# A change to a kernel

A Trainium2 kernel in raw Bass. Each change is traced through the code before it is run; then its result is given, and at the end why.

## The inputs

From the reference program:

~~~python
kernel_name = 'mk_hybrid_d1_jaxref_r8_5f1b7d'
~~~

The reference program's inputs, by name, type and shape:

~~~text
L0_attn_a_x: float32 [8, 512, 128]
L0_attn_a_w_qkv: float32 [128, 384]
L0_attn_a_b_qkv: float32 [384]
L0_attn_a_w_out: float32 [128, 128]
L0_attn_a_b_out: float32 [128]
L0_attn_a_ln_g: float32 [128]
L0_attn_a_ln_b: float32 [128]
L0_attn_b_Wq: float32 [128, 128]
L0_attn_b_Wk: float32 [128, 128]
L0_attn_b_Wv: float32 [128, 128]
L0_attn_b_Wo: float32 [128, 128]
L0_ffn_Wr: float32 [8, 128]
L0_ffn_br: float32 [8]
L0_ffn_W1: float32 [8, 512, 128]
L0_ffn_b1: float32 [8, 512]
L0_ffn_W2: float32 [8, 128, 512]
L0_ffn_b2: float32 [8, 128]
L0_ffn_ln_w: float32 [128]
L0_ffn_ln_b: float32 [128]
~~~

## The kernel

This version passes the check below. Parts that the changes do not touch are left out, as marked.

~~~python
from contextlib import ExitStack
import concourse.bass as bass
import concourse.mybir as mybir
from concourse.alu_op_type import AluOpType as ALU
F32 = mybir.dt.float32
F32R = mybir.dt.float32r
BF16 = mybir.dt.bfloat16
U32 = mybir.dt.uint32
ACT = mybir.ActivationFunctionType
AX = mybir.AxisListType
P = 128
B, L, D = 8, 512, 128
T = L // P
NH, HD = 16, 8
HS = 32
NG = NH // 4
E, F = 8, 512
FT = F // P
J = E * FT
# ... lines 20 to 31 left out
def build(nc, x, out, w):
    ctx = ExitStack()
    with ctx:
        def sb(name, shape, dt=F32):
            return ctx.enter_context(nc.sbuf_tensor(name, shape, dt))
        S = {}
        def sem(name, per):
            S[name] = ctx.enter_context(nc.semaphore(name))
            PER[name] = per
        def wait(eng, name, n, k):
            v = at(name, n, k)
            if not isinstance(v, int) or v > 0:
                eng.wait_ge(S[name], v)
# ... lines 45 to 47 left out
        head_mask = sb("head_mask", [P, P])
# ... lines 49 to 56 left out
        pick = sb("pick", [2 * E, E, P], F32R)
# ... lines 58 to 60 left out
        b2 = sb("b2", [2 * E, D])
        wsh, wsl = sb("wsh", [P, 2, NG * P], F32R), sb("wsl", [P, 2, NG * P], F32R)
        wvh, wvl = sb("wvh", [P, D], F32R), sb("wvl", [P, D], F32R)
        wo = sb("wo", [P, D])
        wqkv = sb("wqkv", [P, 3 * D])
        wout = sb("wout", [P, D])
        wrh, wrl = sb("wrh", [P, E], F32R), sb("wrl", [P, E], F32R)
        bkv = sb("bkv", [P, 2 * D])
        bout = sb("bout", [P, D])
        lnw, lnb = sb("lnw", [P, D]), sb("lnb", [P, D])
        br = sb("br", [P, E])
        cols = sb("cols", [P, 3])
        x0, xa, nrm = sb("x0", [P, T, D]), sb("xa", [P, T, D]), sb("nrm", [P, T, D])
        x1, x2, x3 = sb("x1", [P, T, D]), sb("x2", [P, T, D]), sb("x3", [P, T, D])
        h = [sb("h1", [P, T, D]), sb("h3", [P, T, D])]
        z = sb("z", [P, T, D])
        hh = [sb("hh0", [P, L], F32R), sb("hh1", [P, L], F32R)]
        hl = [sb("hl0", [P, L], F32R), sb("hl1", [P, L], F32R)]
        xnT = sb("xnT", [P, L])
        qT = sb("qT", [P, L])
        kv = sb("kv", [P, T, 2 * D])
        sm = sb("sm", [P, P])
        smx = sb("smx", [P, 4])
        cwT = [sb("cwT0", [2 * E, L], F32R), sb("cwT1", [2 * E, L], F32R)]
        mix = sb("mix", [P, E, L])
# ... lines 86 to 92 left out
        stack = [[parts[:, (2 * g + s) * L:(2 * g + s + 1) * L] for s in range(2)] for g in range(NG)]
        stack_low = [parts[:, (8 + s) * L:(9 + s) * L] for s in range(2)]
        V = sb("V", [P, T, NH, HS])
        hmax = sb("hmax", [P, NG, 4, T])
# ... lines 97 to 100 left out
        o = sb("o", [P, T, D])
        LNS = ["la", "lb", "l1", "l2", "l3", "z1", "z2"]
# ... lines 103 to 113 left out
        bank = [ctx.enter_context(nc.psum_tensor(f"bank{k}", [P, L], F32)) for k in range(8)]
        PV, MISC = bank[6], bank[7]
# ... lines 116 to 119 left out
        sem("x_loaded", 16)
# ... lines 121 to 135 left out
        sem("weighted_done", E)
# ... lines 137 to 141 left out
            sem(f"x{2 * int(s) - 1}_biased", 1)
        for t in "123":
            sem(f"t{t}_turned", 1)
            sem(f"t{t}_high", 1)
            sem(f"t{t}_low", 1)
        for r in "12":
            sem(f"r{r}_logits", 1)
            sem(f"r{r}_pick", 10)
            sem(f"r{r}_ratio", 1)
            sem(f"r{r}_share", 9)
# ... lines 152 to 158 stand in the diff
        sem("kv_done", 2)
        sem("kv_biased", 2)
        sem("q_done", 1)
        sem("q_biased", 1)
        sem("ktv_done", 1)
        sem("ktv_max", 2)
        sem("ktv_exp", 1)
        sem("ktv_soft", 2)
        sem("lin_mixed", 1)
        sem("lin_copied", 1)
        sem("lin_out", 1)
        sem("x1_done", 1)
        sem("stack_mm", 2 * NG)
        sem("stack_low", 2 * NG)
        sem("stack_done", 2 * NG)
# ... lines 174 to 177 left out
        sem("max_spread", 2 * NG)
        sem("max_turned", NG)
        sem("max_in_q", NG)
        sem("pair_mm", 3 * NH)
        sem("exp_done", 3 * NH)
        sem("pv_done", NG)
        sem("pv_copied", NG)
        sem("pv_turned", NG)
        sem("inv_done", NG)
        sem("o_normed", NG)
# ... lines 188 to 190 left out
        sem("x3_done", 1)
# ... lines 192 to 201 left out
        def _(sp):
            def load(name, dst, src):
                sp.dma_start(dst, src).then_inc(S["ld_" + name], 16)
            sp.dma_start(x0[:, :, :], x_tiles[0]).then_inc(S["x_loaded"], 16)
# ... lines 206 to 208 left out
            load("bq", cols[:, 2:3], w["bqkv"][0:D].rearrange("(p a) -> p a", a=1))
            load("bkv", bkv[:, :], w["bqkv"][D:3 * D].partition_broadcast(P))
            load("bout", bout[:, :], w["bout"].partition_broadcast(P))
            load("wout", wout[:, :], w["wout"])
            load("w1", mix[:, :, :], w["w1"].rearrange("p (e n) -> p e n", e=E))
# ... lines 214 to 225 left out
            def body(i, second, more):
                if more:
                    wait(sp, "x1_done", i, 1)
                    sp.dma_start(x0[:, :, :], x_tiles[i + 1]).then_inc(S["x_loaded"], 16)
                if second:
# ... lines 231 to 235 left out
        def _(gp):
            consts = [0]
            def const(ins):
                ins.then_inc(S["pool_const"], 1)
# ... lines 240 to 246 left out
            const(nc.gpsimd.memset(head_mask[:, :], 0.0))
            hm = head_mask[:, :].rearrange("p (h e) -> p h e", e=HD)
# ... lines 249 to 268 left out
            for half in range(2):
                pk = (xnT, qT)[half]
# ... lines 271 to 277 left out
            def rstd(k, n, eps):
# ... lines 279 to 281 left out
                nc.gpsimd.tensor_scalar(ve[:, :], mv[:, :, 1], eps, None, ALU.add).then_inc(S[k + "_vareps"], 1)
# ... lines 283 to 287 left out
            def moe_sum(n, e):
                wait(gp, "weighted_done", n, e + 1)
                if e > 1:
                    wait(gp, "summed", n, e - 1)
                nc.gpsimd.tensor_tensor(acc[:, :], acc[:, :], weighted[e % 2], ALU.add).then_inc(S["summed"], 1)
            def bias_x(s, xt, n):
                k = ("l1", "l3")[s]
                wait(gp, k + "_normed", n, T)
                nc.gpsimd.tensor_tensor(xt[:, :, :], xt[:, :, :], lnb[:, None, :].to_broadcast([P, T, D]),
                                        ALU.add).then_inc(S[f"x{2 * s + 1}_biased"], 1)
            def linear_1(n):
                rstd("la", n, 1e-5)
                wait(gp, "la_normed", n, T)
                nc.gpsimd.tensor_tensor(x0[:, :, :], x0[:, :, :], xa[:, :, :], ALU.add).then_inc(S["x0_sums"], 1)
            def linear_1b(n):
                rstd("lb", n, 1e-5)
                wait(gp, "x0_sums", n, 1)
                nc.gpsimd.tensor_tensor(x0[:, :, :], x0[:, :, :], bout[:, None, :].to_broadcast([P, T, D]),
                                        ALU.add).then_inc(S["x0_sums"], 1)
# ... lines 307 to 309 left out
                router(1, n)
            gp.wait_ge(S["ld_bout"], 16)
            wait(gp, "z_stored", 0, 16)
            linear_1(0)
            linear_1b(0)
            linear_2(0)
            def body(i, second, more):
                if not (isinstance(i, int) and i == B):
                    n1 = 2 * i - 1 if second else 0
                    for e in range(1, E):
# ... lines 320 to 325 stand in the diff
                    rstd("l3", i - 1, 1e-5)
                    bias_x(1, x3, i - 1)
                    router(2, i - 1)
                if second:
                    n2 = 2 * i if not (isinstance(i, int) and i == B) else 2 * i - 1
                    last = isinstance(i, int) and i == B
                    for e in range(1, E):
                        if e == 1 and not last:
                            rstd("z1", i, 1e-12)
                            rstd("l2", i, 1e-5)
                        if e == 2 and more:
                            linear_1(i + 1)
                        if e == 3 and more:
                            linear_1b(i + 1)
                        moe_sum(n2, e)
                    if last:
                        rstd("z2", i - 1, 1e-12)
                        return
                else:
                    rstd("z1", i, 1e-12)
                    rstd("l2", i, 1e-5)
                    linear_1(i + 1)
                    linear_1b(i + 1)
                if second:
                    rstd("z2", i - 1, 1e-12)
                if more:
                    linear_2(i + 1)
            every_iteration(gp, body)
        @block.scalar
        def _(ac):
            def act(out_, in_, fn, name, **kw):
                return nc.scalar.activation(out_, in_, fn, **kw).then_inc(S[name], 1)
            def high_part(t, slot, n):
                wait(ac, f"t{t}_turned", n, 1)
                act(hh[slot][:, :], MISC[:, :], ACT.Copy, f"t{t}_high")
# ... lines 361 to 369 stand in the diff
                nc.scalar.activation(g32[j % RG], bank[j % 4][:, :], ACT.Gelu, bias=b1[:, j:j + 1])
                wait(ac, "down_done", n, j - RG + 1)
                act(gh[j % RG], bank[j % 4][:, :], ACT.Gelu, "gelu_done", bias=b1[:, j:j + 1])
            def moe(n, beside):
# ... lines 374 to 382 stand in the diff
                wait(ac, "ktv_max", n, 2)
                act(sm[:, :], sm[:, :], ACT.Exp, "ktv_exp", bias=smx[:, 0:1], accum_out=smx[:, 1:2])
                wait(ac, "lin_mixed", n, 1)
                act(xnT[:, :], MISC[:, :], ACT.Copy, "lin_copied")
# ... lines 387 to 398 stand in the diff
            def body(i, second, more):
                last = isinstance(i, int) and i == B
# ... lines 401 to 425 stand in the diff
                    if last:
# ... lines 427 to 433 stand in the diff
                    wait(ac, "stack_done", i, u - 1)
                    act(stack_low[u % 2], bank[u % 6][:, :], ACT.Copy, "stack_low", scale=low_rows[:, s:s + 1])
                wait(ac, "v_mm", i, 1)
                act(V[:, :, :, 0:HD], MISC[:, :].rearrange("p (t h d) -> p t h d", t=T, d=HD), ACT.Copy, "v_done")
                if more:
                    linear_2(i + 1)
                for s in range(NH + LAG):
                    if s >= LAG:
                        hd = s - LAG
                        if hd >= RP:
                            wait(ac, "pv_done", i, (hd - RP) // 4 + 1)
                        pr = work[:, (hd % RP) * PW:(hd % RP + 1) * PW]
                        for u, (lo, hi) in enumerate(((0, 512), (512, 1024), (1024, 1280))):
                            wait(ac, "pair_mm", i, 3 * hd + u + 1)
                            act(pr[:, lo:hi], bank[3 + u][:, 0:hi - lo], ACT.Exp, "exp_done", scale=SCALE)
                    if more:
                        if s == 4:
# ... lines 451 to 458 stand in the diff
                        wait(ac, "pv_turned", i, g)
                        act(oT[:, :], PV[:, :], ACT.Copy, "pv_copied")
                wait(ac, "pv_done", i, NG)
                wait(ac, "pv_turned", i, NG - 1)
                act(oT[:, :], PV[:, :], ACT.Copy, "pv_copied")
                wait(ac, "o_turned", i, 1)
                act(oT[:, :], MISC[:, :], ACT.Copy, "o_copied")
            every_iteration(ac, body)
        @block.vector
        def _(ve):
            def stats(k, src, n, ready=None):
                st, mv, _, _ = ln[k]
                for t in range(T):
                    if ready is not None:
                        ready(t)
                    nc.vector.bn_stats(st[:, t, :], src[:, t, :]).then_inc(S[k + "_stats"], 1)
                wait(ve, k + "_stats", n, T)
                settle(ve)
                for t in range(T):
                    nc.vector.bn_aggr(mv[:, t, :], st[:, t, :]).then_inc(S[k + "_moments"], 1)
            def norm(k, dst, src, n):
                st, mv, _, rs = ln[k]
                wait(ve, k + "_rstd", n, 1)
                for t in range(T):
                    nc.vector.tensor_scalar(dst[:, t, :], src[:, t, :], mv[:, t, 0:1], rs[:, t:t + 1],
                                            ALU.subtract, ALU.mult).then_inc(S[k + "_normed"], 1)
# ... lines 485 to 490 left out
            def low_part(t, slot, n):
                wait(ve, f"t{t}_high", n, 1)
                nc.vector.tensor_tensor(hl[slot][:, :], MISC[:, :], hh[slot][:, :].bitcast(F32),
                                        ALU.subtract).then_inc(S[f"t{t}_low"], 1)
            def router_1(r, n):
                k = f"r{r}_pick"
                wait(ve, f"r{r}_logits", n, 1)
                nc.vector.tensor_tensor(lg[:, :, :], MISC[:, 0:T * E].rearrange("p (t e) -> p t e", e=E),
                                        br[:, None, :].to_broadcast([P, T, E]), ALU.add).then_inc(S[k], 1)
# ... lines 500 to 507 left out
            def router_2(r, n):
# ... lines 509 to 512 left out
                nc.vector.tensor_scalar(one_more[:, :], ratio[:, :], 1.0, None, ALU.add).then_inc(S[k], 1)
# ... lines 514 to 522 left out
                                        share[:, :, :, None].to_broadcast([P, T, 2, E]),
                                        ALU.mult).then_inc(S[k], 1)
                wait(ve, k, n, 6)
                nc.vector.tensor_tensor(cw[:, :, :], chosen[:, :, 0, :], chosen[:, :, 1, :], ALU.add).then_inc(S[k], 1)
                wait(ve, k, n, 7)
                nc.vector.tensor_copy(cwp[:, :, 0:E].bitcast(F32R), cw[:, :, :]).then_inc(S[k], 1)
                wait(ve, k, n, 8)
                nc.vector.tensor_tensor(cwp[:, :, E:2 * E], cw[:, :, :], cwp[:, :, 0:E], ALU.subtract).then_inc(S[k], 1)
            def moe_split(n, j):
                wait(ve, "gelu_done", n, j + 1)
# ... lines 533 to 553 stand in the diff
                nc.vector.tensor_tensor(z[:, :, :], MISC[:, :].rearrange("p (t d) -> p t d", t=T), h[s - 1][:, :, :],
                                        ALU.add).then_inc(S[f"z{s}_resid"], 1)
                wait(ve, f"z{s}_resid", n, 1)
                stats(f"z{s}", z, n)
            def end_moe_2(s, n, xin, dst):
                norm(f"z{s}", z, z, n)
                wait(ve, f"z{s}_normed", n, T)
                nc.vector.tensor_tensor(z[:, :, :], z[:, :, :], lnw[:, None, :].to_broadcast([P, T, D]),
                                        ALU.mult).then_inc(S[f"z{s}_affine"], 1)
                wait(ve, f"z{s}_affine", n, 1)
                wait(ve, f"x{2 * s - 1}_biased", n, 1)
                nc.vector.tensor_tensor(dst[:, :, :], z[:, :, :], xin[:, :, :], ALU.add).then_inc(S[f"z{s}_affine"], 1)
            def linear_1a(n):
                wait(ve, "x_loaded", n, 16)
                stats("la", x0, n)
                norm("la", xa, x0, n)
            def linear_1b(n):
                stats("lb", xa, n, lambda t: wait(ve, "la_normed", n, t + 1))
                norm("lb", nrm, xa, n)
# ... lines 573 to 583 stand in the diff
                wait(ve, "ktv_exp", n, 1)
                nc.vector.reciprocal(smx[:, 2:3], smx[:, 1:2]).then_inc(S["ktv_soft"], 1)
                wait(ve, "ktv_soft", n, 1)
                nc.vector.tensor_scalar(sm[:, :], sm[:, :], smx[:, 2:3], None, ALU.mult).then_inc(S["ktv_soft"], 1)
            def linear_2b(n):
                wait(ve, "lin_out", n, 1)
                wait(ve, "x0_sums", n, 2)
                nc.vector.tensor_tensor(x1[:, :, :], MISC[:, :].rearrange("p (t d) -> p t d", t=T), x0[:, :, :],
                                        ALU.add).then_inc(S["x1_done"], 1)
                wait(ve, "x1_done", n, 1)
                stats("l1", x1, n)
            split.n = 0
            ve.wait_ge(S["pool_const"], POOL_CONSTS)
            nc.vector.tensor_copy(pick[:, 0:E // 2, :], xnT[0:2 * E, :].rearrange("p (e n) -> p e n", n=P)).then_inc(S["dve_const"], 1)
            nc.vector.tensor_copy(pick[:, E // 2:E, :], qT[0:2 * E, :].rearrange("p (e n) -> p e n", n=P)).then_inc(S["dve_const"], 1)
            split.n = 2
            for k in ("bkv", "wr", "br"):
                ve.wait_ge(S["ld_" + k], 16)
            split(wrh[:, :], wrl[:, :], lg[:, 0, :], None)
            ve.wait_ge(S["dve_const"], split.n)
# ... lines 604 to 609 stand in the diff
            low_part(1, 0, 0)
            router_1(1, 0)
            router_2(1, 0)
            ve.wait_ge(S["ld_w1"], 16)
# ... lines 614 to 619 stand in the diff
            ve.wait_ge(S["w1_split"], 1)
            nc.vector.memset(smx[:, 3:4], 0.0).then_inc(S["w2_split"], 1)
            for k in ("wk", "wq", "wv", "lnw"):
                ve.wait_ge(S["ld_" + k], 16)
            for s in range(2):
                dst = x3[:, :, :].rearrange("p t (g r) -> p (t g) r", r=HS)
                src = x2[:, s, :].rearrange("p (h d) -> p h d", d=HD)
                nc.vector.memset(x3[:, :, :], 0.0).then_inc(S["dve_const"], 1)
                split.n += 1
                ve.wait_ge(S["dve_const"], split.n)
# ... lines 630 to 634 left out
                ve.wait_ge(S["dve_const"], split.n)
            split(wvh[:, :], wvl[:, :], x2[:, 2, :], None)
            ve.wait_ge(S["dve_const"], split.n)
            assert split.n == DVE_CONSTS
            def body(i, second, more):
                last = isinstance(i, int) and i == B
                def beside_1(j):
                    if not second:
                        return
                    if j == 0:
# ... lines 645 to 684 stand in the diff
                    norm("l3", h[1], x3, i - 1)
# ... lines 686 to 694 stand in the diff
                    wait(ve, "z1_affine", i, 2)
                    stats("l2", x2, i)
                    norm("l2", nrm, x2, i)
                    low_part(2, 0, i)
                    linear_1a(i + 1)
                    stats("lb", xa, i + 1, lambda t: wait(ve, "la_normed", i + 1, t + 1))
# ... lines 701 to 706 stand in the diff
                    return
                for u in range(2 * NG):
                    g, s = u // 2, u % 2
                    wait(ve, "stack_low", i, u + 1)
                    nc.vector.scalar_tensor_tensor(
                        out=stack[g][s], in0=bank[u % 6][:, :], scalar=max_rows[:, s:s + 1],
                        in1=stack_low[u % 2].bitcast(F32), op0=ALU.add, op1=ALU.subtract,
                    ).then_inc(S["stack_done"], 1)
                if second:
                    end_moe_1(2, i - 1, ("z1_affine", i, 2))
                if more:
                    linear_2a(i + 1)
                for s in range(NH + LAG):
                    if s < NH:
                        g, j = s // 4, s % 4
                        for k, qt in enumerate((3, 2, 0, 1)):
# ... lines 723 to 727 left out
                            nc.vector.tensor_tensor_reduce(
                                junk[:, k % 2, 0:n_], bank[b_][:, c:c + n_], causal[:, L - n_:L], 1.0, NEG,
                                ALU.add, ALU.max, hmax[:, g, j, qt:qt + 1]).then_inc(S["max_done"], 1)
# ... lines 731 to 739 left out
                    if s >= 5 and (s - 5) % 4 == 0 and (s - 5) // 4 < NG:
                        g = (s - 5) // 4
                        wait(ve, "max_turned", i, g + 1)
                        nc.vector.tensor_tensor(stack[g][1], stack[g][1].bitcast(F32), MISC[:, :],
                                                ALU.subtract).then_inc(S["max_in_q"], 1)
                    if second:
                        if s == 2:
                            end_moe_2(2, i - 1, x3, z)
                    if more:
                        if s == 2:
                            linear_2b(i + 1)
                        if s == 3:
                            norm("l1", h[0], x1, i + 1)
                        if s == 4:
                            low_part(1, 0, i + 1)
                        if s == 5:
# ... lines 756 to 761 stand in the diff
                wait(ve, "wo_done", i, 1)
                nc.vector.tensor_tensor(x3[:, :, :], MISC[:, :].rearrange("p (t d) -> p t d", t=T), x2[:, :, :],
                                        ALU.add).then_inc(S["x3_done"], 1)
            def normalize(i, g):
                wait(ve, "pv_turned", i, g + 1)
                if g > 0:
                    wait(ve, "o_normed", i, g)
                elif True:
                    wait(ve, "o_normed", i, 0)
                src = MISC[:, :].rearrange("p (t j r) -> p t j r", t=T, r=HS)
                nc.vector.reciprocal(inv[:, :, :], src[:, :, :, HD]).then_inc(S["inv_done"], 1)
                wait(ve, "inv_done", i, g + 1)
                nc.vector.tensor_tensor(
                    o[:, :, :].rearrange("p t (g j d) -> p t g j d", g=NG, d=HD)[:, :, g], src[:, :, :, 0:HD],
                    inv[:, :, :, None].to_broadcast([P, T, 4, HD]), ALU.mult).then_inc(S["o_normed"], 1)
# ... lines 777 to 787 stand in the diff
                    ready(t)
                    ins = nc.tensor.transpose(MISC[:, t * P:(t + 1) * P], src[:, t, :], ident[:, :])
                ins.then_inc(S[name], 1)
            def three(dst, ah, al, bh, bl, start=True, stop=True):
                nc.tensor.matmul(dst, ah, bh, start=start, stop=False)
                nc.tensor.matmul(dst, al, bh, start=False, stop=False)
                return nc.tensor.matmul(dst, ah, bl, start=False, stop=stop)
            def moe_up(n, j, slot):
                c = slice(j * P, (j + 1) * P)
                wait(pe, "gelu_done", n, j - 3)
                three(bank[j % 4][:, :], w1h[:, c], w1l[:, c], hh[slot][:, :], hl[slot][:, :]).then_inc(S["up_done"], 1)
            def moe_down(n, j):
                e, f = j // FT, j % FT
                c = slice(j * P, (j + 1) * P)
                wait(pe, "split_done", n, j + 1)
                if f == 0:
                    wait(pe, "weighted_done", n, e - 1)
                three(bank[4 + e % 2][:, :], w2h[:, c], w2l[:, c], gh[j % RG], gl[j % RG],
                      start=f == 0, stop=f == FT - 1).then_inc(S["down_done"], 1)
            def moe(n, slot, beside):
                for j in range(3):
                    moe_up(n, j, slot)
                for j in range(J):
                    moe_down(n, j)
                    if j + 3 < J:
                        moe_up(n, j + 3, slot)
                    beside(j)
            def moe_back(s, n, nmoe):
                misc_free((f"z{s}_resid", n, 1))
                wait(pe, "summed", nmoe, E - 1)
                for t in range(T):
                    c = slice(t * P, (t + 1) * P)
                    nc.tensor.matmul(MISC[:, c], acc[:, c], ident[:, :], start=True, stop=False)
                    ins = nc.tensor.matmul(MISC[:, c], cwT[s - 1][:, c].bitcast(F32), b2[:, :], start=False, stop=True)
                ins.then_inc(S[f"z{s}_back"], 1)
            def router_1(r, slot, t_, n):
                misc_free((f"r{r}_pick", n, 1))
                for t in range(T):
                    c = slice(t * P, (t + 1) * P)
                    ins = three(MISC[:, t * E:(t + 1) * E], hh[slot][:, c], hl[slot][:, c], wrh[:, :], wrl[:, :])
                ins.then_inc(S[f"r{r}_logits"], 1)
            def router_2(r, n):
                misc_free((f"r{r}_cwT", n, 1))
                wait(pe, f"r{r}_share", n, 9)
                for t in range(T):
# ... lines 833 to 859 stand in the diff
                wait(pe, "ktv_soft", n, 2)
                nc.tensor.matmul(MISC[:, :], sm[:, :], qT[:, :], start=True, stop=True).then_inc(S["lin_mixed"], 1)
            def linear_2b(n):
                misc_free(("x1_done", n, 1))
                for t in range(T):
                    c = slice(t * P, (t + 1) * P)
                    ins = nc.tensor.matmul(MISC[:, c], xnT[:, c], wout[:, :], start=True, stop=True)
                ins.then_inc(S["lin_out"], 1)
            pe.wait_ge(S["pool_const"], POOL_CONSTS)
            pe.wait_ge(S["ld_wqkv"], 16)
# ... lines 870 to 875 stand in the diff
            pe.wait_ge(S["dve_const"], 4)
            router_1(1, 0, 1, 0)
            router_2(1, 0)
            for e in range(E):
                spread_mix(1, 0, e)
            for k in ("b2a", "b2b", "wo"):
                pe.wait_ge(S["ld_" + k], 16)
            pe.wait_ge(S["dve_const"], DVE_CONSTS)
# ... lines 884 to 918 stand in the diff
                        wait(pe, "exp_done", i - 1, 3 * NH)
                    moe(2 * i - 1 if second else 0, 0, beside_1)
                else:
                    n = i - 1
                    turn(h[1], lambda t: wait(pe, "l3_normed", n, t + 1), "t3_turned", n, ("t3_low", n, 1))
                    router_1(2, 1, 3, n)
                    router_2(2, n)
                    for e in range(E):
                        spread_mix(2, n, e)
                if second:
                    if last:
                        wait(pe, "max_done", i - 1, 4 * NH)
                        wait(pe, "exp_done", i - 1, 3 * NH)
                    moe(2 * i - 1 if last else 2 * i, 1, beside_2)
                else:
                    moe_back(1, i, 0)
# ... lines 935 to 940 stand in the diff
                nmoe = 2 * i if second else 0
                wait(pe, "gelu_done", nmoe, J)
                wait(pe, "weighted_done", nmoe, E)
                for u in range(2 * NG):
                    g, s = u // 2, u % 2
                    c = slice(g * P, (g + 1) * P)
                    wait(pe, "stack_done", i, u - 5)
                    if u == 0:
                        wait(pe, "t2_low", i, 1)
                    three(bank[u % 6][:, :], wsh[:, s, c], wsl[:, s, c], hh[0][:, :], hl[0][:, :]
                          ).then_inc(S["stack_mm"], 1)
                misc_free(("v_done", i, 1))
                for t in range(T):
                    c = slice(t * P, (t + 1) * P)
                    ins = three(MISC[:, c], hh[0][:, c], hl[0][:, c], wvh[:, :], wvl[:, :])
                ins.then_inc(S["v_mm"], 1)
                if second:
                    moe_back(2, i - 1, 2 * i)
                if more:
                    linear_2a(i + 1)
                for s in range(NH + LAG):
                    if s < NH:
                        g, rows = s // 4, slice((s % 4) * HS, (s % 4 + 1) * HS)
                        if s == 0:
                            wait(pe, "stack_done", i, 2 * NG)
                        for b_, tiles in enumerate(((3,), (2, 0), (1,))):
                            wait(pe, "max_done", i, 4 * (s - 1) + (1, 3, 4)[b_])
                            for qt in tiles:
                                c0 = Q_BANK[qt][1]
                                ins = nc.tensor.matmul(
                                    bank[b_][:, c0:c0 + (qt + 1) * P], stack[g][1][rows, qt * P:(qt + 1) * P],
                                    stack[g][0][rows, 0:(qt + 1) * P], start=True, stop=True)
                            ins.then_inc(S["logit_mm"], 1)
                    if s >= 5 and (s - 5) % 4 == 0 and (s - 5) // 4 < NG:
# ... lines 975 to 977 left out
                    if s >= LAG:
# ... lines 979 to 981 left out
                        for u, tiles in enumerate(((0,), (1, 3), (2,))):
                            wait(pe, "exp_done", i, 3 * (hd - 1) + u + 1)
                            for kt in tiles:
# ... lines 985 to 988 left out
                                ins = nc.tensor.matmul(bank[b_][:, c0:c0 + P], ident_b[:, :], later[:, :],
                                                       start=False, stop=True)
                            ins.then_inc(S["pair_mm"], 1)
                    if more:
                        n = i + 1
                        if s == 1:
                            linear_2b(n)
                        if s == 4:
                            turn(h[0], lambda t: wait(pe, "l1_normed", n, t + 1), "t1_turned", n, ("t1_low", n, 1))
                        if s == 5:
# ... lines 999 to 1006 stand in the diff
                        values_back(i, (s - LAG - 6) // 4)
                values(i, NG - 1)
                values_back(i, NG - 1)
                turn(o, lambda t: wait(pe, "o_normed", i, NG) if t == 0 else None, "o_turned", i, ("o_copied", i, 1))
                misc_free(("x3_done", i, 1))
                for t in range(T):
                    c = slice(t * P, (t + 1) * P)
                    ins = nc.tensor.matmul(MISC[:, c], oT[:, c], wo[:, :], start=True, stop=True)
# ... lines 1015 to 1021 stand in the diff
                        hd = 4 * g + j
                        a = (hd % RP) * PW + K_OFF[kt]
                        ins = nc.tensor.matmul(PV[j * HS:(j + 1) * HS, kt * P:L], V[:, kt, hd, :],
                                               work[:, a:a + L - kt * P], start=kt == 0, stop=kt == T - 1,
                                               skip_group_check=True)
                ins.then_inc(S["pv_done"], 1)
            def values_back(i, g):
                misc_free(("o_normed", i, g + 1))
                wait(pe, "pv_copied", i, g + 1)
                for t in range(T):
                    ins = nc.tensor.transpose(MISC[:, t * P:(t + 1) * P], oT[:, t * P:(t + 1) * P], ident[:, :])
                ins.then_inc(S["pv_turned"], 1)
# ... lines 1034 to 1036 left out
def kernel(**a):
# ... lines 1038 to 1045 left out
    laid = {
# ... lines 1047 to 1059 left out
        "w1": c(w1.reshape(E * F, D).T),
        "b1": c(f("L0_ffn_b1").reshape(J, P).T),
        "w2": c(w2.reshape(E, D, FT, P).transpose(3, 0, 2, 1).reshape(P, J * D)),
# ... lines 1063 to 1069 left out
    out = nc.dram_tensor("out", (B, L, D), F32, kind="ExternalOutput").ap()
# ... lines 1071 to 1073 left out
~~~

## The check

Each version is built for the chip and then run in the instruction-level simulator with its race detector on. The run must end, and the outputs must be finite and agree with the reference within bounds. A version can fail by a data race, a semaphore race, a deadlock, NaN or inf, wrong values, a read of memory that it has not written, or a refusal by the build. The simulator fills memory that was never written with NaN and refuses most reads of bytes that still belong to an earlier tile.

## Change 1, to the kernel above

~~~diff
--- before.py
+++ after.py
@@ -152,7 +152,8 @@
             sem(f"r{r}_turned", 1)
             sem(f"r{r}_cwT", 1)
             sem(f"r{r}_spread", E)
-            sem(f"r{r}_mix", E)
+            sem(f"r{r}_mix_even", E // 2)
+            sem(f"r{r}_mix_odd", E // 2)
         sem("x0_sums", 2)
         sem("xn_turned", 1)
         sem("xn_ready", 1)
@@ -320,6 +321,7 @@
                         if second and e == 1:
                             rstd("l3", i - 1, 1e-5)
                             bias_x(1, x3, i - 1)
+                        if second and e == 2:
                             router(2, i - 1)
                         moe_sum(n1, e)
                 else:
@@ -361,9 +363,11 @@
             def router(r, n):
                 wait(ac, f"r{r}_turned", n, 1)
                 act(cwT[r - 1][:, :], MISC[0:2 * E, :], ACT.Copy, f"r{r}_cwT")
-            def mix_copy(r, n, e):
+            def mix_copy(r, n, e, nmoe=None):
                 wait(ac, f"r{r}_spread", n, e + 1)
-                act(mix[:, e, :], MISC[:, :], ACT.Copy, f"r{r}_mix")
+                if nmoe is not None:
+                    wait(ac, "weighted_done", nmoe, e + 1)
+                act(mix[:, e, :], MISC[:, :], ACT.Copy, f"r{r}_mix_even")
             def moe_gelu(n, j):
                 wait(ac, "up_done", n, j + 1)
                 wait(ac, "split_done", n, j - RG + 1)
@@ -374,9 +378,10 @@
                 for j in range(J):
                     moe_gelu(n, j)
                     beside(j)
-            def linear_1(n):
+            def linear_1a(n):
                 wait(ac, "xn_turned", n, 1)
                 act(xnT[:, :], MISC[:, :], ACT.Identity, "xn_ready", scale=cols[:, 0:1], bias=cols[:, 1:2])
+            def linear_1b(n):
                 wait(ac, "q_done", n, 1)
                 act(qT[:, :], MISC[:, :], ACT.Identity, "q_biased", bias=cols[:, 2:3])
             def linear_2(n):
@@ -387,12 +392,13 @@
             for k in ("g", "b", "bq"):
                 ac.wait_ge(S["ld_" + k], 16)
             ac.wait_ge(S["dve_const"], 2)
-            linear_1(0)
+            linear_1a(0)
+            linear_1b(0)
             linear_2(0)
             high_part(1, 0, 0)
             router(1, 0)
             ac.wait_ge(S["w1_split"], 1)
-            for e in range(E):
+            for e in range(0, E, 2):
                 mix_copy(1, 0, e)
             ac.wait_ge(S["ld_b1"], 16)
             ac.wait_ge(S["w2_split"], 1)
@@ -401,25 +407,28 @@
                 def beside_1(j):
                     if not second:
                         return
-                    if j == 5:
+                    if j == 6:
                         high_part(3, 1, i - 1)
-                    if j == 9:
+                    if j == 17:
                         router(2, i - 1)
-                    if j >= 12 and (j - 12) % 3 == 0 and (j - 12) // 3 < 6:
-                        mix_copy(2, i - 1, (j - 12) // 3)
+                    if j in (21, 25, 29):
+                        mix_copy(2, i - 1, (j - 21) // 2, 2 * i - 1)
                 def beside_2(j):
-                    if j in (0, 1) and not last:
-                        mix_copy(2, i - 1, 6 + j)
-                    if j == 10 and not last:
+                    if j == 0 and not last:
+                        mix_copy(2, i - 1, 6, 2 * i - 1)
+                    if j == 14 and not last:
                         high_part(2, 0, i)
-                    if j == 20 and more:
-                        linear_1(i + 1)
+                    if more:
+                        if j == 21:
+                            linear_1a(i + 1)
+                        if j == 29:
+                            linear_1b(i + 1)
                 if not last:
                     moe(2 * i - 1 if second else 0, beside_1)
                 else:
                     high_part(3, 1, i - 1)
                     router(2, i - 1)
-                    for e in range(E):
+                    for e in range(0, E, 2):
                         mix_copy(2, i - 1, e)
                 if second:
                     moe(2 * i - 1 if last else 2 * i, beside_2)
@@ -427,7 +436,8 @@
                         return
                 else:
                     high_part(2, 0, i)
-                    linear_1(i + 1)
+                    linear_1a(i + 1)
+                    linear_1b(i + 1)
                 for u in range(2 * NG):
                     g, s = u // 2, u % 2
                     wait(ac, "stack_mm", i, u + 1)
@@ -451,8 +461,8 @@
                             high_part(1, 0, i + 1)
                         if s == 7:
                             router(1, i + 1)
-                        if s >= 8 and s < 16:
-                            mix_copy(1, i + 1, s - 8)
+                        if s in (9, 11, 13, 15):
+                            mix_copy(1, i + 1, s - 9)
                     if s >= LAG + 5 and (s - LAG - 5) % 4 == 0:
                         g = (s - LAG - 5) // 4
                         wait(ac, "pv_done", i, g + 1)
@@ -533,21 +543,25 @@
                 wait(ve, "down_done", n, j - RG + 1)
                 nc.vector.tensor_tensor(gl[j % RG], g32[j % RG], gh[j % RG].bitcast(F32),
                                         ALU.subtract).then_inc(S["split_done"], 1)
-            def moe_weigh(n, e):
+            def mix_copy(r, n, e, nmoe=None):
+                wait(ve, f"r{r}_spread", n, e + 1)
+                if nmoe is not None:
+                    wait(ve, "weighted_done", nmoe, e + 1)
+                nc.vector.tensor_copy(mix[:, e, :], PV[:, :]).then_inc(S[f"r{r}_mix_odd"], 1)
+            def moe_weigh(n, e, r, nb):
                 wait(ve, "down_done", n, FT * e + FT)
+                wait(ve, f"r{r}_mix_even" if e % 2 == 0 else f"r{r}_mix_odd", nb, e // 2 + 1)
                 if e >= 2:
                     wait(ve, "summed", n, e - 2)
                 nc.vector.tensor_tensor(acc[:, :] if e == 0 else weighted[e % 2], bank[4 + e % 2][:, :],
                                         mix[:, e, :], ALU.mult).then_inc(S["weighted_done"], 1)
-            def moe(n, first_e, beside):
+            def moe(n, r, nb, beside):
                 for j in range(J):
                     moe_split(n, j)
                     if j >= 5 and (j - 5) % FT == 0:
-                        if j == 5:
-                            first_e()
-                        moe_weigh(n, (j - 5) // FT)
+                        moe_weigh(n, (j - 5) // FT, r, nb)
                     beside(j)
-                moe_weigh(n, E - 1)
+                moe_weigh(n, E - 1, r, nb)
             def end_moe_1(s, n, z_free):
                 wait(ve, f"z{s}_back", n, 1)
                 wait(ve, *z_free)
@@ -573,11 +587,13 @@
             def linear_1c(n):
                 for c in range(2):
                     wait(ve, "kv_done", n, c + 1)
-                    nc.vector.tensor_tensor(kv[:, 2 * c:2 * c + 2, :], MISC[:, :].rearrange("p (t d) -> p t d", t=2),
+                    nc.vector.tensor_tensor(kv[:, 2 * c:2 * c + 2, :],
+                                            (MISC, PV)[c][:, :].rearrange("p (t d) -> p t d", t=2),
                                             bkv[:, None, :].to_broadcast([P, 2, 2 * D]),
                                             ALU.add).then_inc(S["kv_biased"], 1)
+            def linear_1d(n):
                 wait(ve, "ktv_done", n, 1)
-                nc.vector.tensor_tensor(sm[:, :], MISC[:, 0:P], head_mask[:, :], ALU.add).then_inc(S["ktv_max"], 1)
+                nc.vector.tensor_tensor(sm[:, :], PV[:, 0:P], head_mask[:, :], ALU.add).then_inc(S["ktv_max"], 1)
                 wait(ve, "ktv_max", n, 1)
                 nc.vector.tensor_reduce(smx[:, 0:1], sm[:, :], AX.X, ALU.max, negate=True).then_inc(S["ktv_max"], 1)
             def linear_2a(n):
@@ -604,6 +620,7 @@
             linear_1a(0)
             linear_1b(0)
             linear_1c(0)
+            linear_1d(0)
             linear_2a(0)
             linear_2b(0)
             norm("l1", h[0], x1, 0)
@@ -614,6 +631,8 @@
             split(w1h[:, :], w1l[:, :], mix[:, :, :].rearrange("p e n -> p (e n)"), None)
             ve.wait_ge(S["dve_const"], split.n)
             nc.vector.memset(smx[:, 3:4], 0.0).then_inc(S["w1_split"], 1)
+            for e in range(1, E, 2):
+                mix_copy(1, 0, e)
             ve.wait_ge(S["ld_w2"], 16)
             split(w2h[:, :], w2l[:, :], work[:, 0:J * P], None)
             ve.wait_ge(S["dve_const"], split.n)
@@ -645,40 +664,49 @@
                         stats("l3", x3, i - 1)
                     if j == 2:
                         norm("l3", h[1], x3, i - 1)
-                    if j == 5:
+                    if j == 7:
                         low_part(3, 1, i - 1)
-                    if j == 6:
+                    if j == 11:
                         router_1(2, i - 1)
-                    if j == 8:
+                    if j == 13:
                         router_2(2, i - 1)
+                    if j in (21, 25, 29):
+                        mix_copy(2, i - 1, (j - 21) // 2 + 1, 2 * i - 1)
                 def beside_2(j):
                     if last:
                         return
-                    if j == 1:
+                    if j == 0:
+                        mix_copy(2, i - 1, 7, 2 * i - 1)
+                    if j == 4:
                         end_moe_1(1, i, ("z_stored", i, 0))
-                    if j == 3:
+                    if j == 6:
                         end_moe_2(1, i, x1, x2)
                         wait(ve, "z1_affine", i, 2)
                         stats("l2", x2, i)
-                    if j == 6:
+                    if j == 8:
                         wait(ve, "xn_turned", i, 1)
                         norm("l2", nrm, x2, i)
-                    if j == 10:
+                    if j == 15:
                         low_part(2, 0, i)
                     if more:
+                        if j == 10:
+                            wait(ve, "x_loaded", i + 1, 16)
+                            stats("la", x0, i + 1)
                         if j == 12:
-                            linear_1a(i + 1)
+                            norm("la", xa, x0, i + 1)
                         if j == 14:
                             stats("lb", xa, i + 1, lambda t: wait(ve, "la_normed", i + 1, t + 1))
                         if j == 16:
                             wait(ve, "t2_turned", i, 1)
                             norm("lb", nrm, xa, i + 1)
-                        if j == 20:
+                        if j == 25:
                             linear_1c(i + 1)
+                        if j == 30:
+                            linear_1d(i + 1)
                 if not last:
                     if second:
                         wait(ve, "x3_done", i - 1, 1)
-                    moe(2 * i - 1 if second else 0, lambda: wait(ve, "z2_back", i - 2, 1) if False else None, beside_1)
+                    moe(2 * i - 1 if second else 0, 1, i, beside_1)
                 else:
                     wait(ve, "x3_done", i - 1, 1)
                     stats("l3", x3, i - 1)
@@ -686,9 +714,10 @@
                     low_part(3, 1, i - 1)
                     router_1(2, i - 1)
                     router_2(2, i - 1)
+                    for e in range(1, E, 2):
+                        mix_copy(2, i - 1, e)
                 if second:
-                    moe(2 * i - 1 if last else 2 * i,
-                        (lambda: None) if last else (lambda: wait(ve, "z1_back", i, 1)), beside_2)
+                    moe(2 * i - 1 if last else 2 * i, 2, i - 1, beside_2)
                 else:
                     end_moe_1(1, i, ("z_stored", i, 0))
                     end_moe_2(1, i, x1, x2)
@@ -701,6 +730,7 @@
                     wait(ve, "t2_turned", i, 1)
                     norm("lb", nrm, xa, i + 1)
                     linear_1c(i + 1)
+                    linear_1d(i + 1)
                 if last:
                     end_moe_1(2, i - 1, ("z_stored", i - 1, 16))
                     end_moe_2(2, i - 1, x3, z)
@@ -756,6 +786,8 @@
                             router_1(1, i + 1)
                         if s == 6:
                             router_2(1, i + 1)
+                        if s in (9, 11, 13, 15):
+                            mix_copy(1, i + 1, s - 8)
                     if s >= LAG + 6 and (s - LAG - 6) % 4 == 0:
                         normalize(i, (s - LAG - 6) // 4)
                 normalize(i, NG - 1)
@@ -777,11 +809,11 @@
             every_iteration(ve, body)
         @block.tensor
         def _(pe):
-            read_by = [None]
-            def misc_free(reader):
-                if read_by[0] is not None:
-                    wait(pe, *read_by[0])
-                read_by[0] = reader
+            read_by = {}
+            def misc_free(reader, which="MISC"):
+                if which in read_by:
+                    wait(pe, *read_by[which])
+                read_by[which] = reader
             def turn(src, ready, name, n, reader):
                 misc_free(reader)
                 for t in range(T):
@@ -833,27 +865,31 @@
                     ins = nc.tensor.transpose(MISC[0:2 * E, t * P:(t + 1) * P], cwp[:, t, :], ident[:, :])
                 ins.then_inc(S[f"r{r}_turned"], 1)
             def spread_mix(r, n, e):
-                misc_free((f"r{r}_mix", n, e + 1))
+                if e % 2 == 0:
+                    misc_free((f"r{r}_mix_even", n, e // 2 + 1))
+                else:
+                    misc_free((f"r{r}_mix_odd", n, e // 2 + 1), "PV")
                 wait(pe, f"r{r}_cwT", n, 1)
-                nc.tensor.matmul(MISC[:, :], pick[:, e, :], cwT[r - 1][:, :], start=True, stop=True
+                nc.tensor.matmul((MISC, PV)[e % 2][:, :], pick[:, e, :], cwT[r - 1][:, :], start=True, stop=True
                                  ).then_inc(S[f"r{r}_spread"], 1)
             def linear_1a(n):
                 turn(nrm, lambda t: wait(pe, "lb_normed", n, t + 1), "xn_turned", n, ("xn_ready", n, 1))
             def linear_1b(n):
                 for c in range(2):
-                    misc_free(("kv_biased", n, c + 1))
+                    misc_free(("kv_biased", n, c + 1), ("MISC", "PV")[c])
                     if c == 0:
                         wait(pe, "xn_ready", n, 1)
                     for t in range(2 * c, 2 * c + 2):
-                        ins = nc.tensor.matmul(MISC[:, (t % 2) * 2 * D:(t % 2 + 1) * 2 * D], xnT[:, t * P:(t + 1) * P],
+                        ins = nc.tensor.matmul((MISC, PV)[c][:, (t % 2) * 2 * D:(t % 2 + 1) * 2 * D], xnT[:, t * P:(t + 1) * P],
                                                wqkv[:, D:3 * D], start=True, stop=True)
                     ins.then_inc(S["kv_done"], 1)
+            def linear_1c(n):
                 misc_free(("q_biased", n, 1))
                 nc.tensor.matmul(MISC[:, :], wqkv[:, 0:D], xnT[:, :], start=True, stop=True).then_inc(S["q_done"], 1)
-                misc_free(("ktv_max", n, 1))
+                misc_free(("ktv_max", n, 1), "PV")
                 wait(pe, "kv_biased", n, 2)
                 for t in range(T):
-                    ins = nc.tensor.matmul(MISC[:, 0:P], kv[:, t, 0:D], kv[:, t, D:2 * D], start=t == 0, stop=t == T - 1)
+                    ins = nc.tensor.matmul(PV[:, 0:P], kv[:, t, 0:D], kv[:, t, D:2 * D], start=t == 0, stop=t == T - 1)
                 ins.then_inc(S["ktv_done"], 1)
             def linear_2a(n):
                 misc_free(("lin_copied", n, 1))
@@ -870,6 +906,7 @@
             pe.wait_ge(S["ld_wout"], 16)
             linear_1a(0)
             linear_1b(0)
+            linear_1c(0)
             linear_2a(0)
             linear_2b(0)
             turn(h[0], lambda t: wait(pe, "l1_normed", 0, t + 1), "t1_turned", 0, ("t1_low", 0, 1))
@@ -884,35 +921,35 @@
             def body(i, second, more):
                 last = isinstance(i, int) and i == B
                 if second:
-                    read_by[0] = ("x3_done", i - 1, 1)
+                    read_by["MISC"] = ("x3_done", i - 1, 1)
+                    read_by["PV"] = ("pv_copied", i - 1, NG)
                 def beside_1(j):
                     if not second:
                         return
                     n = i - 1
-                    if j == 4:
+                    if j == 3:
                         turn(h[1], lambda t: wait(pe, "l3_normed", n, t + 1), "t3_turned", n, ("t3_low", n, 1))
-                    if j == 6:
+                    if j == 8:
                         router_1(2, 1, 3, n)
-                    if j == 9:
+                    if j == 14:
                         router_2(2, n)
-                    if j >= 12 and (j - 12) % 3 == 0 and (j - 12) // 3 < 6:
-                        e = (j - 12) // 3
-                        wait(pe, "weighted_done", 2 * i - 1, e + 1)
-                        spread_mix(2, n, e)
+                    if j in (18, 22, 26, 30):
+                        spread_mix(2, n, (j - 18) // 2)
+                        spread_mix(2, n, (j - 18) // 2 + 1)
                 def beside_2(j):
                     if last:
                         return
-                    if j in (0, 1):
-                        spread_mix(2, i - 1, 6 + j)
                     if j == 1:
                         moe_back(1, i, 2 * i - 1)
-                    if j == 9:
+                    if j == 10:
                         turn(nrm, lambda t: wait(pe, "l2_normed", i, t + 1), "t2_turned", i, ("t2_low", i, 1))
                     if more:
-                        if j == 19:
+                        if j == 18:
                             linear_1a(i + 1)
-                        if j == 20:
+                        if j == 22:
                             linear_1b(i + 1)
+                        if j == 26:
+                            linear_1c(i + 1)
                 if not last:
                     if second:
                         wait(pe, "max_done", i - 1, 4 * NH)
@@ -935,6 +972,7 @@
                     turn(nrm, lambda t: wait(pe, "l2_normed", i, t + 1), "t2_turned", i, ("t2_low", i, 1))
                     linear_1a(i + 1)
                     linear_1b(i + 1)
+                    linear_1c(i + 1)
                 if last:
                     moe_back(2, i - 1, 2 * i - 1)
                     return
@@ -999,8 +1037,9 @@
                             router_1(1, 0, 1, n)
                         if s == 7:
                             router_2(1, n)
-                        if 8 <= s < 16:
+                        if 8 <= s < 16 and s % 2 == 0:
                             spread_mix(1, n, s - 8)
+                            spread_mix(1, n, s - 7)
                     if s >= LAG + 4 and (s - LAG - 4) % 4 == 0:
                         values(i, (s - LAG - 4) // 4)
                     if s >= LAG + 6 and (s - LAG - 6) % 4 == 0:
@@ -1015,7 +1054,7 @@
                 ins.then_inc(S["wo_done"], 1)
             def values(i, g):
                 wait(pe, "v_done", i, 1)
-                wait(pe, "pv_copied", i, g)
+                misc_free(("pv_copied", i, g + 1), "PV")
                 wait(pe, "exp_done", i, 3 * (4 * g + 4))
                 for kt in range(T):
                     for j in range(4):
~~~

### Trace

1. The hunks in order:
 - Semaphores: `r{r}_mix` becomes `r{r}_mix_even` and `r{r}_mix_odd`, E//2 = 4 per round each.
 - Pool: `router(2, i - 1)` moves from e == 1 to e == 2.
 - Scalar: `mix_copy` takes only even e from MISC, with an optional `weighted_done` wait. `linear_1` is split in two. The `beside` slots move. In the head loop, copies move from s = 8..15 to s in (9, 11, 13, 15).
 - Vector: it gains `mix_copy` for odd e from PV (bank 6). `moe_weigh` waits on the mix semaphores. kv chunk 1 and ktv now read PV. The `beside` slots move. The head loop gains copies at s = 9, 11, 13, 15.
 - Tensor: `read_by` is now a dictionary for MISC and PV. `spread_mix` alternates banks, kv chunk 1 and ktv go to PV, and `linear_1c` is split off. In the head loop, pairs of spreads run at s = 8, 10, 12, 14. `values` uses `misc_free(..., "PV")`.

2. Counts. For e = 0, 2, 4, 6 the waits ask e//2+1 = 1, 2, 3, 4 on even. For e = 1, 3, 5, 7 they ask 1..4 on odd. Each engine increments only its own name, four times per round. Spread e waits for the previous reader of its own bank, and `spread` counts 1..8 in program order on one queue. No count disagrees.

3. Prologue. Do the split copies write over `mix`, which holds w1, too early? The Vector copies follow `split(w1h...)` and its `dve_const` wait. Scalar waits `w1_split`, which is raised after that wait. PE issues spreads 0..7, and each waits for the copy two earlier. Scalar and Vector stand in their loops independently, so this finishes.
 For kv, chunk 0 is in MISC and chunk 1 in PV. q waits `kv_biased` 1, and ktv in PV waits `kv_biased` 2. Vector's `linear_1c` reads both chunks before `linear_1d` waits `ktv_done`. The new Vector operands have one PSUM input each plus SBUF, which is legal. Closed by `misc_free(("ktv_max", n, 1), "PV")`.

4. The expert loops. Is the shifted schedule circular?
 - In `beside_1`, PE spreads e = 0, 1 at j = 18, after issuing `moe_up` 21. Scalar's copy at j = 21 needs `up_done` 22 (index 21), already issued. PE's next spread is at j = 22.
 - The last pair is at j = 30. Its copies are at `beside_2` j = 0, and PE first needs MISC again at j = 1 (`moe_back`). Up 0..2 are issued before then.
 - `weighted_done` for e+1 = 8 comes from `moe_weigh(n, E - 1)`, ahead of Vector's j = 0 copy.
 - In `beside_2`, kv is at PE j = 22 and read at Vector j = 25, with up 25 issued at PE j = 22. q is at PE j = 26 and read by Scalar at j = 29, with up 29 issued at j = 26.
 - Pool's router at e == 2 follows `moe_sum` 1, which needs Vector's weigh 1 at j = 9. Vector's `router_1` and `router_2` are at 11 and 13.
 The three-ahead distance is kept, so no cycle appears here.

5. Head loop at i = 0, where `more` holds. PE order within one s is: logits, then the turn of maxima at s = 5, 9, 13, 17, then the pairs for hd = s − LAG, then the `more` block, then values.
 At s = 8 PE issues spread 0 into MISC, with recorded reader `("r1_mix_even", 1, 1)`, and spread 1 into PV, with reader `("r1_mix_odd", 1, 1)`.
 Scalar's order within one s is: first the three `Exp` calls, each under `wait(ac, "pair_mm", i, 3 * hd + u + 1)`, then `if s in (9, 11, 13, 15): mix_copy(...)`. So the even copy 0 happens only after the exps of s = 9.

6. Who writes MISC next after s = 8? At s = 9, `(s - 5) % 4 == 0` holds with g = 1. Vector's matching block does `wait(ve, "max_turned", i, g + 1)` and then reads `MISC[:, :]`. PE's producer is therefore in its matching branch at s = 9; its three body lines (975–977) are left out. An overwrite of MISC must wait for the last recorded reader, which `misc_free` does for every printed MISC writer. That wait is `r1_mix_even` 1 of round 1.

7. Can Scalar supply it? Scalar at s = 9 must first pass `pair_mm` for hd = 9 − LAG. PE issues that pair in `if s >= LAG`, which stands after the maxima branch of the same s. PE is held in the maxima branch, so the pair is not issued. The cycle is: PE turn at s = 9 → Scalar copy 0 → Scalar exps of s = 9 → PE pairs of s = 9 → PE turn at s = 9.
 It needs LAG ≤ 9. LAG's definition is left out. The earliest pair reads `stack[g][1]` after `max_in_q` at s = 5, so LAG is about 5 or slightly more, and the cycle holds for any such value.

8. Could Vector break it? Vector at s = 9 passes the maxima of head 9, then stands at `max_turned` 2. Its own copy 1 comes later and does not serve MISC. Nothing on Vector or Pool increments `r1_mix_even`.
 Did the old order have this? The old Scalar copy 0 was at s = 8, after exps whose pairs PE had issued at s = 8 before the spread. PE's turn at s = 9 then found it done. Moving the copy to s = 9 put it behind pairs that lie beyond the turn.

9. PV in the same loop. If LAG were 4, `values(i, 0)` at s = 8 would wait `r1_mix_odd` 1, which Vector raises at s = 9 after logits of s = 9 that PE has not issued. With LAG = 5, values 0 is at s = 9, again ahead of Vector's copy only if Vector is stuck. After the logits of s = 9 are issued Vector would move on, so PV alone does not decide. The same MISC pattern recurs at s = 13: spread 4 at s = 12, copied at s = 13.

10. Weighing. The expert loops, prologue and counts close. The MISC hand-over between s = 8 and s = 9 is met in the first iteration and on every schedule, provided the unseen turn goes through `misc_free` and LAG is at most 9. If the unseen branch had no such wait, the fault would instead be that the turn overwrites MISC before Scalar's copy 0, but the kernel's uniform discipline makes the wait the expected form. The forecast is that PE, Scalar and Vector stop in the head loop of the first iteration.

Verdict before the run: it deadlocks (chance of passing: 6 in 100).

### Result

The version deadlocked.

~~~text
DeadlockException: Deadlock detected!
simulate(): machine quiescent with 14 timeline(s) still parked — deadlock:
  Core 0: PE waits for ACT, ACT waits for PE.
  The program has branches, so an instruction said to be still to come may never run.
  Core 0: PE is stuck at I-6265 (EventSemaphore, just before kernel.py:821): r1_mix_even (Sem190) is 4 and must be >= 5. ACT I-1077 (Activation, kernel.py:359) would add 1, but comes 3 instructions after I-1071, where ACT is stuck; 7 more instructions would add 
~~~

## Trying a fix

Steps 5 to 7 found it: `r1_mix_even` stands at the prologue's 4, and line 821, the transpose in `turn`, needs round 1's first copy, 5. ACT's copy must precede the next slot's exps. Vector's copies, one slot late too, could likewise block `values` if LAG is even.

~~~diff
--- before.py
+++ after.py
@@ -462,6 +462,6 @@
                         if s == 7:
                             router(1, i + 1)
-                        if s in (9, 11, 13, 15):
-                            mix_copy(1, i + 1, s - 9)
+                        if s in (8, 10, 12, 14):
+                            mix_copy(1, i + 1, s - 8)
                     if s >= LAG + 5 and (s - LAG - 5) % 4 == 0:
                         g = (s - LAG - 5) // 4
@@ -787,6 +787,6 @@
                         if s == 6:
                             router_2(1, i + 1)
-                        if s in (9, 11, 13, 15):
-                            mix_copy(1, i + 1, s - 8)
+                        if s in (8, 10, 12, 14):
+                            mix_copy(1, i + 1, s - 7)
                     if s >= LAG + 6 and (s - LAG - 6) % 4 == 0:
                         normalize(i, (s - LAG - 6) // 4)
~~~

Each copy now stands in the slot of its spread. The exps before it need only pairs that PE issues ahead of that spread, and Vector's maxima need only that slot's logits. Both banks can therefore be freed before the next turn or `values`. Indices and counts stay 0 to 7 and four per semaphore. The left-out head-loop lines and the shifted expert loops, not reached before, are the remaining risk; the printed waits there close. Chance of passing: 85 in 100.

The patched version passed the check.

The pass bears out the hand-over cure; no chip ran it. It gives up the slot between spread and copy. The Vector hunk rests on a guess at `LAG` and is unproven alone.

"must precede" holds for the copies due at `s` 8 and 12; no maxima turn comes at 11 or 15, and whether `values_back` asks it of the other two depends on `LAG`. The exps also wait for `pv_done` once `hd >= RP`. What Vector's maxima need stands partly in left-out lines.

## Why change 1 failed

The deciding rule comes from the code: each engine runs its stream in order, and a copy must not stand behind work that PE issues after the MISC write awaiting that copy. Before the change, each copy stood in the slot of its spread. A chip would hang too: the Trainium skill's page on debugging hangs lists an unsatisfiable set of semaphore waits as a cause.

The trace in hindsight. Steps 5 to 7 decided it, and they hold. Step 6 rested on the omitted body of the maxima branch; the message settles that PE's turn waits on `r1_mix_even`. Step 7 guessed "LAG is about 5 or slightly more". `LAG` is not printed, and the place where ACT is held only fits exps that run at that `s`.

Step 9's case of `LAG` 4 did not arise: by its reasoning PE would have stopped in `values` at `s` 8, before the turn. For another even `LAG` the doubt about PV stays open, because the failing run stopped on MISC first. The patched version also copies odd entries in the slot of their spread, ahead of the next slot's logits, so it does not have that fault.

To carry over. When a copy out of a shared PSUM bank moves to a later loop slot, list that bank's next writer on PE and check that nothing ahead of the copy on its own engine waits, directly or through another engine, for work that PE issues after that writer.
